# A change to a kernel

A Trainium2 kernel in Tile for eight cores. Each change is traced through the code before it is run; then its result is given, and at the end why.

## The inputs

From the reference program:

~~~python
kernel_name = 'mk_conv_preact_d2_conv_nchw96_8468e6'
~~~

The reference program's inputs, by name, type and shape, before any split over the cores:

~~~text
x: bfloat16 [4, 96, 256, 256]
L0_conv_Wq: bfloat16 [96, 96]
L0_conv_bq: bfloat16 [96]
L0_conv_Wk: bfloat16 [96, 96]
L0_conv_bk: bfloat16 [96]
L0_conv_Wv: bfloat16 [96, 96]
L0_conv_bv: bfloat16 [96]
L0_conv_Wp: bfloat16 [96, 96]
L0_conv_bp: bfloat16 [96]
L0_conv_lepe_w: bfloat16 [96, 1, 3, 3]
L0_conv_lepe_b: bfloat16 [96]
L1_conv_in_proj_w: bfloat16 [192, 96]
L1_conv_conv_w: bfloat16 [96, 1, 3, 3]
L1_conv_conv_b: bfloat16 [96]
L1_conv_x_proj_w: bfloat16 [2, 8, 96]
L1_conv_dt_proj_w: bfloat16 [2, 96, 6]
L1_conv_dt_proj_b: bfloat16 [2, 96]
L1_conv_A_logs: bfloat16 [192, 1]
L1_conv_Ds: bfloat16 [192]
L1_conv_out_norm_w: bfloat16 [96]
L1_conv_out_norm_b: bfloat16 [96]
L1_conv_out_proj_w: bfloat16 [96, 96]
L1_conv_scale_w: bfloat16 [1, 96, 1, 1]
~~~

## The kernel

This version passes the check below. Parts that the changes do not touch are left out, as marked.

~~~python
import concourse.bass as bass
from concourse import mybir
from concourse.libnrt import ArmIdentity, get_dma_mask_from_physical
from concourse.masks import make_identity
BF = mybir.dt.bfloat16
F32 = mybir.dt.float32
U32 = mybir.dt.uint32
ACT = mybir.ActivationFunctionType
OP = mybir.AluOpType
AX = mybir.AxisListType
ds = bass.ds
C = 96
NB = 16
BW = 2048
NS = 8
SW = 4096
GROUP = [list(range(8))]
PHYS = {ArmIdentity(k, n=128).logical: k for k in range(128)}
TAPS = [(4, 0, 0)] + [(3 * (a + 1) + (b + 1), a, b) for a in (-1, 0, 1) for b in (-1, 0, 1) if (a, b) != (0, 0)]
def input_shard_spec():
    return {"x": (("core_a", "core_b"), None, "hbm", None)}
def _ap(t):
    return t.ap() if hasattr(t, "ap") and callable(getattr(t, "ap")) else t
def kernel(tc, ins, outs):
    nc = tc.nc
# ... lines 26 to 31 left out
    wp = wp_cm.__enter__()
    xf = [wp.tile([C, BW], BF, name=f"xf{i}") for i in range(NB)]
    xw_loc = [nc.dram_tensor(f"xw_loc{p}", [128, 6144], BF) for p in range(4)]
    xw_all = nc.dram_tensor("xw_all", [4, 8, 128, 6144], BF)
    ctxd = [nc.dram_tensor(f"ctxd{t}", [128, 6144], BF) for t in range(4)]
    bcd = [nc.dram_tensor(f"bcd{i}", [16, 512], BF) for i in range(NB)]
    szd = [nc.dram_tensor(f"szd{i}", [C, BW], BF) for i in range(NB)]
    dld = [nc.dram_tensor(f"dld{i}", [C, BW], BF) for i in range(NB)]
    dbd = [nc.dram_tensor(f"dbd{i}", [C, BW], BF) for i in range(NB)]
    ydd = [nc.dram_tensor(f"ydd{i}", [C, BW], BF) for i in range(12)]
    oall = [nc.dram_tensor(f"oall{i}", [8, C, BW], BF) for i in range(NB)]
    sums = wp.tile([C, 2], F32, name="sums")
    ident = wp.tile([128, 128], BF, name="ident")
    Gm = wp.tile([C, C], F32, name="Gm")
    for i in range(NB):
        nc.sync.dma_start(out=xf[i][:], in_=x[0, :, ds(8 * i + par * (120 - 16 * i), 8), :].rearrange("c h w -> c (h w)"))
    def ld(name, ap, shape):
        t = wp.tile(shape, BF, name=name)
        nc.sync.dma_start(out=t[:], in_=ap)
        return t
    def col(name, key):
        return ld(name, ins[key].rearrange("(c o) -> c o", o=1), [C, 1])
    make_identity(nc, ident[:])
    l0_cm = tc.sbuf_pool(name="l0", bufs=1)
    l0 = l0_cm.__enter__()
    wt = [l0.tile([C, 32, 64], BF, name=f"q{i}") for i in range(NB)]
    dg = [[l0.tile([128, 128], BF, name=f"dg{t}_{k}") for k in range(3)] for t in range(4)]
    idx = [[[l0.tile([128, 1], U32, name=f"ix{t}_{k}_{h}") for h in range(2)] for k in range(3)] for t in range(4)]
# ... lines 60 to 65 left out
    tapw = wp.tile([C, 2, 9], BF, name="tapw")
    nc.sync.dma_start(out=tapw[:, 0, :], in_=ins["L1_conv_conv_w"].rearrange("c o a b -> c (o a b)"))
    Win = ld("Win", ins["L1_conv_in_proj_w"].rearrange("(h o) c -> o h c", h=2), [C, 2, C])
    cb = col("cb", "L1_conv_conv_b")
# ... lines 70 to 72 left out
    xp6 = wp.tile([6, 2, C], BF, name="xp6")
    dtT = wp.tile([6, 2, C], BF, name="dtT")
    xpT = wp.tile([C, 2, 2], BF, name="xpT")
    dtb = wp.tile([C, 2], BF, name="dtb")
    alog = wp.tile([C, 2], BF, name="alog")
    dsk = wp.tile([C, 2], BF, name="dsk")
    for d, sel in ((0, par), (1, npar)):
        xpw = ins["L1_conv_x_proj_w"][ds(sel, 1), :, :]
        nc.sync.dma_start(out=xp6[:, d, :], in_=xpw[:, 0:6, :].rearrange("o r c -> (o r) c"))
        nc.sync.dma_start(out=xpT[:, d, :], in_=xpw[:, 6:8, :].rearrange("o r c -> c (o r)"))
        nc.sync.dma_start(out=dtT[:, d, :], in_=ins["L1_conv_dt_proj_w"][ds(sel, 1), :, :].rearrange("o c r -> (o r) c"))
# ... lines 84 to 86 left out
    mhalf = wp.tile([C, 1], F32, name="mhalf")
    nc.gpsimd.memset(mhalf[:], -0.5)
    def gn_finish(tag, every, psp):
        pr = wp.tile([C, 2, 2], F32, name=f"pr{tag}")
        nc.vector.tensor_copy(pr[:], every[:, ds(base, 2), :])
        tot = wp.tile([C, 2], F32, name=f"tot{tag}")
        nc.vector.tensor_tensor(tot[:], pr[:, 0, :], pr[:, 1, :], OP.add)
        ps = psp.tile([C, 2], F32, name="gnp")
        nc.tensor.matmul(ps[:], Gm[:], tot[:], start=True, stop=True)
        me = wp.tile([C, 2], F32, name=f"me{tag}")
        nc.vector.tensor_copy(me[:], ps[:])
        v = wp.tile([C, 1], F32, name=f"v{tag}")
# ... lines 99 to 101 left out
        rs = wp.tile([C, 1], F32, name=f"rs{tag}")
        nc.gpsimd.tensor_tensor(rs[:], v[:], mhalf[:], OP.pow)
        nb = wp.tile([C, 1], F32, name=f"nb{tag}")
        nc.vector.scalar_tensor_tensor(nb[:], me[:, 0:1], -1.0, rs[:], OP.mult, OP.mult)
        return rs, nb
    ev1 = wp.tile([C, 8, 2], F32, name="ev1")
    mxf = l0.tile([C, 512], BF, name="mxf")
    def maxpool(i, pool):
        xv = xf[i][:].rearrange("c (r f) -> c r f", r=8)
        m1 = pool.tile([C, 4, 256], BF, name="m1", bufs=2)
        nc.vector.tensor_tensor(m1[:], xv[:, 0:4, :], xv[:, 4:8, :], OP.max)
        nc.vector.tensor_tensor(m1[:, 0:2, :], m1[:, 0:2, :], m1[:, 2:4, :], OP.max)
        nc.vector.tensor_tensor(m1[:, 0, :], m1[:, 0, :], m1[:, 1, :], OP.max)
        nc.vector.tensor_reduce(mxf[:, i * 32:(i + 1) * 32], m1[:, 0, :].rearrange("c (w k) -> c w k", k=8), AX.X, OP.max)
    NM = 3
    with tc.sbuf_pool(name="p1", bufs=2) as p1, tc.psum_pool(name="pg1", bufs=1) as pg:
        Pg = p1.tile([32, 32, 3], BF, name="Pg", bufs=1)
        nc.vector.tensor_copy(Pg[:], ident[:32, :32].rearrange("p (a o) -> p a o", o=1).to_broadcast([32, 32, 3]))
        pgv = Pg[:].rearrange("p a b -> p (a b)")
        psg = pg.tile([C, C], F32, name="gmp")
        nc.tensor.matmul(psg[:], pgv, pgv, start=True, stop=True)
        nc.vector.tensor_scalar(Gm[:], psg[:], 1.0 / (3 * 65536.0), None, OP.mult)
        AB = (1, 4, 6, 9, 11, 14)
        ND = NB - len(AB)
        bst = p1.tile([C, ND * 4, 6], F32, name="bst", bufs=1)
        acc = p1.tile([C, 2, len(AB)], F32, name="acc", bufs=1)
        jd = 0
        for i in range(NB):
            if i in AB:
                j = AB.index(i)
                jk = p1.tile([C, BW], BF, name="jk")
                nc.scalar.activation(jk[:], xf[i][:], ACT.Identity, accum_out=acc[:, 0, j:j + 1])
                jk = p1.tile([C, BW], BF, name="jk")
# ... lines 135 to 139 left out
        mv = p1.tile([C, 2], F32, name="mv")
        nc.vector.bn_aggr(mv[:], bst[:])
        a2 = p1.tile([C, 2], F32, name="a2")
        nc.vector.tensor_reduce(a2[:], acc[:], AX.X, OP.add)
        m2 = p1.tile([C, 1], F32, name="m2")
# ... lines 145 to 153 left out
    with tc.sbuf_pool(name="s2", bufs=1) as s2:
        dall = s2.tile([C, 8, 2, 512], BF, name="dall")
        d32 = s2.tile([C, 512], F32, name="d32")
        dsl = s2.tile([C, 2, 512], BF, name="dsl")
        def norm1(i):
            o = wt[i][:].rearrange("c w (r k) -> c r w k", r=8)
            v = xf[i][:].rearrange("c (r w k) -> c r w k", r=8, k=8)
            if i % 4 == 2:
                nc.scalar.activation(o, v, ACT.Identity, scale=rs1[:], bias=nb1[:])
            else:
                eng = nc.gpsimd if i % 4 == 3 else nc.vector
                eng.tensor_scalar(o, v, rs1[:], nb1[:], OP.mult, OP.add)
            nc.sync.dma_start(out=xw_loc[i // 4][(i % 4) * 32:(i % 4) * 32 + 32, :].rearrange("n (c p) -> c n p", c=C), in_=wt[i][:])
        with tc.collective(replica_groups=GROUP, shared_outs=[dall[:], xw_all[:, :, :, :]], sems=5) as cc:
            def piece(p):
                for i in range(4 * p, 4 * p + 4):
                    norm1(i)
                inc = cc.remote_dma_broadcast_einops(xw_all[p], xw_loc[p][:, :], remote_sem=cc.sems[1 + p], repeat="R n f -> S R n f")
                cc.wait_inc(cc.sems[1 + p], inc, acquire=[xw_all[p]])
# ... lines 173 to 182 left out
        with tc.psum_pool(name="pw", bufs=2) as pw, tc.sbuf_pool(name="sw", bufs=1) as sw:
            def tr(name, src, scale=None):
                ps = pw.tile([C, C], BF, name="trp")
                nc.tensor.transpose(ps[:], src, ident[:C, :C])
                t = wp.tile([C, C], BF, name=name)
                nc.vector.tensor_copy(t[:], ps[:])
                return t
            def mm(name, lhsT, rhs, shape, scale=1.0, dt=BF):
                ps = pw.tile(shape, F32, name="mmp")
                nc.tensor.matmul(ps[:], lhsT, rhs, start=True, stop=True)
                t = wp.tile(shape, dt, name=name)
                nc.vector.tensor_scalar(t[:], ps[:], scale, None, OP.mult)
                return t
            WqT, WkT, WvT = tr("WqT", Wq[:]), tr("WkT", Wk[:]), tr("WvT", Wv[:])
            sc = float(C) ** -0.5
# ... lines 198 to 200 left out
            bsum = sw.tile([C, 1], BF, name="bsum")
            nc.vector.tensor_tensor(bsum[:], bv[:], lb[:], OP.add)
            bout = mm("bout", Wp[:], bsum[:], [C, 1], 1.0, F32)
            nc.vector.tensor_tensor(bout[:], bout[:], bp[:], OP.add)
            lepf = sw.tile([C, 9], F32, name="lepf")
            nc.vector.tensor_copy(lepf[:], lepw[:])
            taps = sw.tile([C, 9], F32, name="taps")
            nc.vector.tensor_copy(tapw[:, 1, :], tapw[:, 0, ::-1])
            nc.vector.tensor_copy(taps[:], tapw[:, ds(par, 1), :].rearrange("c o t -> c (o t)"))
            Lt = wp.tile([C, 9, C], BF, name="Lt")
            Ct = wp.tile([C, 9, C], BF, name="Ct")
            for t in range(9):
                nc.vector.tensor_scalar(Lt[:, t, :], Wp[:], lepf[:, t:t + 1], None, OP.mult)
                tmp = sw.tile([C, C], BF, name="ctmp", bufs=2)
                nc.vector.tensor_scalar(tmp[:], Win[:, 0, :], taps[:, t:t + 1], None, OP.mult)
                ps = pw.tile([C, C], BF, name="trp")
                nc.tensor.transpose(ps[:], tmp[:], ident[:C, :C])
                nc.vector.tensor_copy(Ct[:, t, :], ps[:])
            WzT = tr("WzT", Win[:, 1, :])
            tmp = sw.tile([C, C], BF, name="wos")
            nc.vector.tensor_scalar(tmp[:], Wo[:], scw[:], None, OP.mult)
            WoT = tr("WoT", tmp[:])
            Wd = [mm(f"Wd{d}", xp6[:, d, :], dtT[:, d, :], [C, C]) for d in range(2)]
            LBC = wp.tile([C, 4 * 16], BF, name="LBC")
            nc.vector.memset(LBC[:], 0.0)
            for q in range(4):
                nc.vector.tensor_copy(LBC[:, q * 4:q * 4 + 17 * 3 + 1:17], xpT[:, q // 2, q % 2:q % 2 + 1].to_broadcast([C, 4]))
            C96 = wp.tile([C, C], BF, name="C96")
            nc.vector.tensor_scalar(C96[:], ident[:C, :C], 96.0, -1.0, OP.mult, OP.add)
            dsum = wp.tile([C, 1], F32, name="dsum")
            nc.vector.tensor_tensor(dsum[:], dsk[:, 0:1], dsk[:, 1:2], OP.add)
            Ev = wp.tile([C, 16], BF, name="Ev")
            nc.vector.memset(Ev[:], 0.0)
            nc.vector.memset(Ev[:, 0:16:5], 1.0)
            Eb = wp.tile([4, 4, C], BF, name="Eb")
            nc.vector.tensor_copy(Eb[:], ident[:4, :4].rearrange("p (a o) -> p a o", o=1).to_broadcast([4, 4, C]))
            negA = wp.tile([C, 2], F32, name="negA")
            nc.scalar.activation(negA[:], alog[:], ACT.Exp)
            nc.vector.tensor_scalar(negA[:], negA[:], -1.0, None, OP.mult)
            cbf = wp.tile([C, 1], F32, name="cbf")
            nc.vector.tensor_copy(cbf[:], cb[:])
            dtbf = wp.tile([C, 2], F32, name="dtbf")
            nc.vector.tensor_copy(dtbf[:], dtb[:])
            onwf = sw.tile([C, 2], F32, name="onwf")
            nc.vector.tensor_copy(onwf[:, 0:1], onw[:])
            nc.vector.tensor_copy(onwf[:, 1:2], onb[:])
            WoTw = wp.tile([C, C], BF, name="WoTw")
            nc.vector.tensor_scalar(WoTw[:], WoT[:], onwf[:, 0:1], None, OP.mult)
            WoTb = wp.tile([C, C], BF, name="WoTb")
            nc.vector.tensor_scalar(WoTb[:], WoT[:], onwf[:, 1:2], None, OP.mult)
        with tc.psum_pool(name="ps2", bufs=2) as ps2:
            def topk(t):
                S = s2.tile([128, 4096], F32, name="S", bufs=1)
                for blk in range(8):
                    pp, rh = blk // 2, blk % 2
                    ps = ps2.tile([128, 512], F32, name="sps")
                    for n, (a, b) in enumerate(((0, 0), (0, 1), (1, 0))):
                        nc.tensor.matmul(ps[:], dsl[:, a, t * 128:(t + 1) * 128], dall[:, rh * 4:rh * 4 + 4, b, pp * 128:pp * 128 + 128], start=n == 0, stop=n == 2)
                    nc.scalar.activation(S[:, blk * 512:(blk + 1) * 512], ps[:], ACT.Copy)
                v8 = s2.tile([128, 8], F32, name="v8", bufs=2)
                i8 = s2.tile([128, 8], U32, name="i8", bufs=2)
                nc.vector.max(v8[:], S[:])
                nc.vector.max_index(i8[:], v8[:], S[:])
                nm = s2.tile([128, 1], F32, name="nm", bufs=2)
                nc.vector.tensor_scalar(nm[:], v8[:, 0:1], -1.0, None, OP.mult)
                w3 = s2.tile([128, 3], F32, name="w3", bufs=2)
                nc.scalar.activation(w3[:], v8[:, 0:3], ACT.Exp, bias=nm[:])
                ws = s2.tile([128, 1], F32, name="ws", bufs=2)
# ... lines 269 to 275 left out
            def lepe(i):
                for u in range(4):
                    xu = wt[i][:, u * 8:(u + 1) * 8, :].rearrange("c w (r k) -> c r w k", r=8)
                    L = ps2.tile([C, 8, 8, 8], F32, name="L", bufs=3)
# ... lines 280 to 285 left out
                    Q = ps2.tile([C, 8, 64], F32, name="Q")
# ... lines 287 to 292 left out
    acc2 = wp.tile([C, 2, NB], F32, name="acc2")
    table = xw_all[:, :, :, :].rearrange("a r n (h f) -> (a r n h) f", h=2)
    with tc.sbuf_pool(name="s4", bufs=2) as s4, tc.psum_pool(name="ps4", bufs=1) as ps4:
        CS, CT, ST, SG = {}, {}, {}, {}
        def gather(t, h):
            Gk = []
            for k in range(3):
                g = s4.tile([128, 3072], BF, name=f"G{k}", bufs=1)
                nc.gpsimd.indirect_dma_start(out=g[:], out_offset=None, in_=table, in_offset=bass.IndirectOffsetOnAxis(ap=idx[t][k][h][:, :1], axis=0))
                Gk.append(g)
            CS[t, h] = (Gk, s4.tile([128, 3072], BF, name="cs", bufs=1))
        def context(t, h, b):
            Gk, cs = CS[t, h]
            ps = ps4.tile([128, 512], F32, name="cp")
            for k in range(3):
                nc.tensor.matmul(ps[:], dg[t][k][:], Gk[k][:, b * 512:(b + 1) * 512], start=k == 0, stop=k == 2)
            nc.scalar.activation(cs[:, b * 512:(b + 1) * 512], ps[:], ACT.Copy)
            if b == 5:
                nc.sync.dma_start(out=ctxd[t][:, h * 3072:(h + 1) * 3072], in_=cs[:])
        def load_ctx(i):
            ctx = s4.tile([C, 32, 64], BF, name="ctx", bufs=2)
            nc.sync.dma_start(out=ctx[:], in_=ctxd[i // 4][(i % 4) * 32:(i % 4) * 32 + 32, :].rearrange("n (c p) -> c n p", c=C))
            CT[i] = ctx
        def scores(u):
            i, w0 = u // 2, (u % 2) * 16
            ctx = CT[i]
            S = ps4.tile([128, 8, 64], F32, name="S", bufs=2)
# ... lines 320 to 322 left out
            mx = s4.tile([128, 8], F32, name="mx")
            nc.vector.tensor_reduce(mx[:], S[:], AX.X, OP.max)
            E = s4.tile([128, 8, 64], F32, name="E")
            nc.vector.tensor_tensor(E[:], S[:], mx[:].rearrange("p (a o) -> p a o", o=1).to_broadcast([128, 8, 64]), OP.subtract)
            Eb16 = s4.tile([128, 8, 64], BF, name="Eb16")
            nc.scalar.activation(Eb16[:], E[:], ACT.Exp)
            vsb = s4.tile([128, 8, C], BF, name="vsb", bufs=3)
            for m4 in range(2):
                V = ps4.tile([128, 4, C], F32, name="V")
# ... lines 332 to 336 left out
        def weights(u):
            Eb16 = ST[u][0]
            sm = s4.tile([128, 8], F32, name="sm")
            nc.vector.tensor_reduce(sm[:], Eb16[:], AX.X, OP.add)
            nc.vector.reciprocal(sm[:], sm[:])
            at = s4.tile([128, 8, 64], BF, name="at")
            nc.gpsimd.tensor_tensor(at[:], Eb16[:], sm[:].rearrange("p (a o) -> p a o", o=1).to_broadcast([128, 8, 64]), OP.mult)
            ST[u][2] = at
        def transp(u):
            at = ST[u][2]
            aT = ps4.tile([128, 4, 128], BF, name="aT")
            for g in range(4):
                nc.tensor.transpose(aT[:, g, :], at[:, 2 * g:2 * g + 2, :].rearrange("p a k -> p (a k)"), ident[:])
            aTs = s4.tile([128, 4, 128], BF, name="aTs")
            nc.vector.tensor_copy(aTs[:], aT[:])
            ST[u].append(aTs)
        def apply(u):
            i, h2 = u // 2, u % 2
            _, vsb, _, aTs = ST.pop(u)
            if h2 == 0:
                SG[i] = s4.tile([C, 2, BW], BF, name="sg")
            for pa in range(2):
                av = ps4.tile([C, 8, 64], F32, name=f"av{pa}")
# ... lines 360 to 365 left out
        def finish(i):
            nc.scalar.activation(xf[i][:], SG[i][:, ds(par, 1), :].rearrange("c o f -> c (o f)"), ACT.Identity, accum_out=acc2[:, 0, i:i + 1])
            nc.scalar.activation(SG[i][:, 1, :], SG[i][:, 0, :], ACT.Square, accum_out=acc2[:, 1, i:i + 1])
# ... lines 369 to 375 left out
        NU = 2 * NB
        for k in range(NU + 4):
# ... lines 378 to 398 left out
            if k % 2 == 1 and 0 <= (k - 4) // 2 < NB and k >= 4:
                finish((k - 4) // 2)
    l0_cm.__exit__(None, None, None)
    sums2 = wp.tile([C, 2], F32, name="sums2")
    nc.vector.tensor_reduce(sums2[:], acc2[:], AX.X, OP.add)
    ev2 = wp.tile([C, 8, 2], F32, name="ev2")
    l1_cm = tc.sbuf_pool(name="l1", bufs=1)
    l1 = l1_cm.__enter__()
    hal = l1.tile([C, 8, 256], BF, name="hal")
    with tc.collective(replica_groups=GROUP, shared_outs=[ev2[:], hal[:]], sems=2) as cc:
        inc = cc.remote_dma_broadcast_einops(ev2[:], sums2[:], remote_sem=cc.sems[0], repeat="R p f -> S p R f")
        inc2 = cc.remote_dma_broadcast_einops(hal[:], xf[NB - 1][:, 7 * 256:], remote_sem=cc.sems[1], repeat="R p f -> S p R f")
        cc.wait_inc(cc.sems[0], inc, acquire=[ev2[:]])
        cc.wait_inc(cc.sems[1], inc2, acquire=[hal[:]])
    with tc.psum_pool(name="pg2", bufs=1) as pg:
        rs2, nb2 = gn_finish("2", ev2, pg)
    hrow = l1.tile([C, 256], BF, name="hrow")
    nc.vector.tensor_copy(hrow[:], hal[:, ds(base + npar, 1), ::-1].rearrange("c o f -> c (o f)"))
    def norm2(o, i):
        nc.vector.tensor_scalar(o, i, rs2[:], nb2[:], OP.mult, OP.add)
    NRES = 4
    yd = [l1.tile([C, BW], BF, name=f"yd{i}") for i in range(NRES)]
    hfin = wp.tile([C, 1], F32, name="hfin")
    with tc.sbuf_pool(name="a1", bufs=2) as a1, tc.psum_pool(name="pa1", bufs=2) as pa1:
        xnt = [a1.tile([C, 10, 258], BF, name=f"xnt{k}", bufs=1) for k in range(3)]
        for k in range(3):
            nc.gpsimd.memset(xnt[k][:], 0.0)
        us, xns, dl, e1 = {}, {}, {}, {}
        hp = [None]
        def norm(i):
            xn = xnt[i % 3]
            xns[i] = xn
            with tc.high_priority():
                norm2(xn[:, 1:9, 1:257], xf[i][:].rearrange("c (r f) -> c r f", r=8))
                if i > 0:
                    norm2(xn[:, 0, 1:257], xf[i - 1][:, 7 * 256:])
                norm2(xn[:, 9, 1:257], xf[i + 1][:, 0:256] if i < NB - 1 else hrow[:])
            us[i] = a1.tile([C, BW], BF, name="u", bufs=4)
        def conv(i, b, between=(), after=0):
            xn = xns[i]
            U = pa1.tile([C, 1024], F32, name="U", bufs=3)
            between = list(between)
            for hf in range(2):
                r0 = 4 * b + 2 * hf
                for n, (t, a, bb) in enumerate(TAPS):
                    nc.tensor.matmul(U[:, hf * 512:hf * 512 + 512].rearrange("c (r f) -> c r f", r=2), Ct[:, t, :], xn[:, r0 + 1 + a:r0 + 3 + a, 1 + bb:257 + bb], start=n == 0, stop=n == 8)
                    if between and 9 * hf + n >= after:
                        between.pop(0)()
            return lambda: nc.scalar.activation(us[i][:, b * 1024:(b + 1) * 1024], U[:], ACT.Silu, bias=cbf[:])
        def gate(i, b):
            xn = xns[i]
            Z = pa1.tile([C, 1024], F32, name="U", bufs=3)
            for hf in range(2):
                r0 = 4 * b + 2 * hf
                nc.tensor.matmul(Z[:, hf * 512:hf * 512 + 512].rearrange("c (r f) -> c r f", r=2), WzT[:], xn[:, r0 + 1:r0 + 3, 1:257], start=True, stop=True)
            def evac():
                sz = a1.tile([C, 1024], BF, name="sz", bufs=4)
                nc.scalar.activation(sz[:], Z[:], ACT.Silu)
                nc.sync.dma_start(out=szd[i][:, b * 1024:(b + 1) * 1024], in_=sz[:])
            return evac
        def rows(i):
            u = us[i]
            bcp = pa1.tile([16, 512], F32, name="D")
            for j in range(4):
                nc.tensor.matmul(bcp[:], LBC[:, j * 16:(j + 1) * 16], u[:, j * 512:(j + 1) * 512], start=j == 0, stop=j == 3)
            bcs = a1.tile([16, 512], BF, name="bcs")
            nc.scalar.activation(bcs[:], bcp[:], ACT.Copy)
            nc.sync.dma_start(out=bcd[i][:, :], in_=bcs[:])
        def delta(i, b, d, hf):
            u = us[i]
            if hf == 0:
                dl[i, b, d] = a1.tile([C, 1024], BF, name=f"dl{d}", bufs=5 if d == 0 else 4)
            t = dl[i, b, d]
            o = b * 1024 + hf * 512
            D = pa1.tile([C, 512], F32, name="D")
            nc.tensor.matmul(D[:], Wd[d][:], u[:, o:o + 512], start=True, stop=True)
            nc.scalar.activation(t[:, hf * 512:hf * 512 + 512], D[:], ACT.Softplus, bias=dtbf[:, d:d + 1])
            if hf == 1:
                e = a1.tile([C, 1024], BF, name=f"e{d}", bufs=4 if d == 0 else 3)
                (nc.gpsimd if d else nc.vector).tensor_tensor(e[:], t[:], u[:, b * 1024:(b + 1) * 1024], OP.mult)
                e1[i, b, d] = e
                if d == 1:
                    nc.sync.dma_start(out=dld[i][:, b * 1024:(b + 1) * 1024], in_=t[:])
        def scan0(i, b):
            sl = slice(b * 1024, (b + 1) * 1024)
            bt = []
            for q in range(3):
                t = a1.tile([C, 1024], BF, name=f"bc{q}", bufs=2)
                nc.sync.dma_start(out=t[:], in_=bcd[i][q * 4 + 2 * b:q * 4 + 2 * b + 2, :].rearrange("(o j) n -> o (j n)", o=1).to_broadcast([C, 1024]))
                bt.append(t)
            dA = a1.tile([C, 1024], F32, name="dA", bufs=4)
            nc.scalar.activation(dA[:], dl[i, b, 0][:], ACT.Exp, scale=negA[:, 0:1])
            e0 = e1[i, b, 0]
            nc.vector.tensor_tensor(e0[:], e0[:], bt[0][:], OP.mult)
            h = a1.tile([C, 1024], BF, name="h")
            nc.vector.tensor_tensor_scan(h[:], dA[:], e0[:], 0.0 if hp[0] is None else hp[0][:, 1023:1024], OP.mult, OP.add)
            hp[0] = h
            if i < NRES:
                y, ysl = yd[i], sl
            else:
                y, ysl = a1.tile([C, 1024], BF, name="ysp"), slice(0, 1024)
            t0 = bt[1]
            nc.vector.tensor_tensor(t0[:], h[:], bt[1][:], OP.mult)
            nc.vector.scalar_tensor_tensor(y[:, ysl], us[i][:, sl], dsum[:], t0[:], OP.mult, OP.add)
            if i >= NRES:
                nc.sync.dma_start(out=ydd[i - NRES][:, sl], in_=y[:, ysl])
            f1 = e1[i, b, 1]
            nc.gpsimd.tensor_tensor(f1[:], f1[:], bt[2][:], OP.mult)
            nc.sync.dma_start(out=dbd[i][:, sl], in_=f1[:])
        with tc.manual_schedule(engines={mybir.EngineType.PE, mybir.EngineType.Activation}):
            norm(0)
            norm(1)
            for s in range(NS + 1):
                P = [(2 * s - 2 + i, b) for i in range(2) for b in range(2)] if s else []
                work = [(lambda i=i, b=b, d=d, hf=hf: delta(i, b, d, hf)) for i, b in P for d in range(2) for hf in range(2)]
                if s < NS:
                    c0 = conv(2 * s, 0, work[:9], 9)
                    c1 = conv(2 * s, 1, work[9:])
                    c2 = conv(2 * s + 1, 0)
                else:
                    for w in work:
                        w()
                for i, b in P:
                    scan0(i, b)
                if s < NS:
                    c0()
                    c1()
                    c2()
                    gs = [gate(2 * s, 0), gate(2 * s, 1)]
                    for g in gs:
                        g()
                    if s + 1 < NS:
                        norm(2 * s + 2)
                    rows(2 * s)
                    conv(2 * s + 1, 1)()
                    gs = [gate(2 * s + 1, 0), gate(2 * s + 1, 1)]
                    for g in gs:
                        g()
# ... lines 537 to 540 left out
    hev = wp.tile([C, 8, 1], F32, name="hev")
    with tc.collective(replica_groups=GROUP, shared_outs=[hev[:]], sems=1) as cc:
        inc = cc.remote_dma_broadcast_einops(hev[:], hfin[:], remote_sem=cc.sems[0], repeat="R p f -> S p R f")
        cc.wait_inc(cc.sems[0], inc, acquire=[hev[:]])
    hin0 = wp.tile([C, 1], F32, name="hin0")
    nc.vector.tensor_copy(hin0[:], hev[:, ds(base + npar, 1), :].rearrange("c o f -> c (o f)"))
    with tc.sbuf_pool(name="b1", bufs=2) as b1, tc.psum_pool(name="pb1", bufs=2) as pb1, tc.collective(
        replica_groups=GROUP, shared_outs=[o[:, :, :] for o in oall], sems=NB
    ) as cc:
        nc.scalar.preload_act_table_set("natural_log_exp_and_others")
        eps4 = b1.tile([4, 1], F32, name="eps4", bufs=1)
        nc.vector.memset(eps4[:], 1e-5)
        L, T1, YC, RR = {}, {}, {}, {}
        hb = [hin0, 0]
        def load(i):
            d = b1.tile([C, BW], BF, name="dl")
            nc.scalar.dma_start(out=d[:], in_=dld[i][:, :])
            e = b1.tile([C, BW], BF, name="db")
            nc.scalar.dma_start(out=e[:], in_=dbd[i][:, :])
            z = b1.tile([C, BW], BF, name="sz", bufs=4)
            nc.scalar.dma_start(out=z[:], in_=szd[i][:, :])
            c = b1.tile([4, 512], BF, name="c1r")
            nc.scalar.dma_start(out=c[:], in_=bcd[i][12:16, :])
            if i < NRES:
                y = yd[i]
            else:
                y = b1.tile([C, BW], BF, name="yl")
                nc.scalar.dma_start(out=y[:], in_=ydd[i - NRES][:, :])
            L[i] = (d, e, z, c, y)
        def scan(i):
            d, e, z, c, y = L[i]
            for b in (1, 0):
                sl = slice(b * 1024, (b + 1) * 1024)
                dA = b1.tile([C, 1024], F32, name="dA")
                nc.scalar.activation(dA[:], d[:, sl], ACT.Exp, scale=negA[:, 1:2])
                h = b1.tile([C, 1024], BF, name="h", bufs=5)
                nc.vector.tensor_tensor_scan(h[:, ::-1], dA[:, ::-1], e[:, sl][:, ::-1], hb[0][:, 0:1], OP.mult, OP.add)
                hn = b1.tile([C, 1], F32, name="hn")
                nc.vector.tensor_copy(hn[:], h[:, 0:1])
                hb[0] = hn
                for hf in range(2):
                    j = 2 * b + hf
                    Cp = pb1.tile([C, 512], F32, name="Cp")
                    nc.tensor.matmul(Cp[:], Eb[:4, j, :], c[:], start=True, stop=True)
                    nc.vector.tensor_tensor(h[:, hf * 512:hf * 512 + 512], h[:, hf * 512:hf * 512 + 512], Cp[:], OP.mult)
                T1[i, b] = h
        def center(i):
            y = L[i][4]
            yc = b1.tile([C, BW], BF, name="yc")
            YC[i] = yc
            var = pb1.tile([4, 512], F32, name="var", bufs=1)
            for j in range(4):
                b, hf = j // 2, j % 2
                sl = slice(j * 512, (j + 1) * 512)
                Y = pb1.tile([C, 512], F32, name="Y")
                nc.tensor.matmul(Y[:], C96[:], y[:, sl], start=True, stop=False)
                nc.tensor.matmul(Y[:], C96[:], T1[i, b][:, hf * 512:hf * 512 + 512], start=False, stop=True)
                nc.scalar.activation(yc[:, sl], Y[:], ACT.Copy, scale=1.0 / C)
                sq = b1.tile([C, 512], BF, name="sq")
                nc.gpsimd.tensor_tensor(sq[:], yc[:, sl], yc[:, sl], OP.mult)
                nc.tensor.matmul(var[:], Ev[:, j * 4:j * 4 + 4], sq[:], start=j == 0, stop=j == 3)
            vs = b1.tile([4, 512], F32, name="vs", bufs=1)
            nc.scalar.activation(vs[:], var[:], ACT.Ln, scale=1.0 / C, bias=eps4[:])
            rr = b1.tile([4, 512], BF, name="rr")
            nc.scalar.activation(rr[:], vs[:], ACT.Exp, scale=-0.5)
            RR[i] = rr
        def project(i):
            yc, z = YC[i], L[i][2]
            nc.vector.tensor_tensor(yc[:], yc[:], z[:], OP.mult)
            oo = b1.tile([C, 2, BW], BF, name="oo", bufs=2)
            for j in range(4):
                sl = slice(j * 512, (j + 1) * 512)
                R = pb1.tile([C, 512], F32, name="R", bufs=1)
                nc.tensor.matmul(R[:], Eb[:4, j, :], RR[i][:], start=True, stop=True)
                nc.vector.tensor_tensor(yc[:, sl], yc[:, sl], R[:], OP.mult)
                O = pb1.tile([C, 512], F32, name="O")
                nc.tensor.matmul(O[:], ident[:C, :C], xf[i][:, sl], start=True, stop=False)
                nc.tensor.matmul(O[:], WoTb[:], z[:, sl], start=False, stop=False)
                nc.tensor.matmul(O[:], WoTw[:], yc[:, sl], start=False, stop=True)
                nc.scalar.activation(oo[:, 0, sl], O[:], ACT.Copy)
            nc.gpsimd.tensor_copy(oo[:, 1, :], oo[:, 0, ::-1])
            nc.sync.dma_start(out=out[0, :, 8 * i:8 * i + 8, :].rearrange("c h w -> c (h w)"), in_=oo[:, 0, :])
            for arm in tc.SwitchCoreId([mybir.EngineType.Pool], n=128):
                r = arm.logical % 8
                root = PHYS[arm.logical - r]
                if r:
                    to = ArmIdentity(root, n=128).pa
                    cc.remote_dma(oall[i][r], oo[:, r % 2, :], remote_sem=cc.sems[i], pid=to.pnc, routing_id=to.rid, dma_engine_mask=get_dma_mask_from_physical(int(arm), root))
                else:
                    if i == NB - 1:
                        cc.wait_entry_barrier(synchronizes=[oall[i][:, :, :]])
                    n = sum(bin(get_dma_mask_from_physical(PHYS[arm.logical + q], root)).count("1") for q in range(1, 8))
                    cc.wait_inc(cc.sems[i], n, acquire=[oall[i][:, :, :]])
        def store(i):
            for arm in tc.SwitchCoreId([mybir.EngineType.SP], n=128):
                if arm.logical % 8 == 0:
                    for R_ in range(1, 8):
                        b_, hf = R_ // 2, R_ % 2
                        r0 = 8 * i if hf == 0 else 128 + 8 * (NB - 1 - i)
                        nc.sync.dma_start(out=out[b_, :, r0:r0 + 8, :].rearrange("c h w -> c (h w)"), in_=oall[i][R_])
        load(NB - 1)
        for k in range(NB + 3):
            if k + 1 < NB:
                load(NB - 1 - (k + 1))
            if k < NB:
                scan(NB - 1 - k)
            if 0 <= k - 1 < NB:
                center(NB - 1 - (k - 1))
            if 0 <= k - 2 < NB:
                project(NB - 1 - (k - 2))
            if 0 <= k - 3 < NB:
                store(NB - 1 - (k - 3))
    l1_cm.__exit__(None, None, None)
    wp_cm.__exit__(None, None, None)
~~~

## The check

Each version is built for the chip and then run in the instruction-level simulator with its race detector on. The run must end, and the outputs must be finite and agree with the reference within bounds. A version can fail by a data race, a semaphore race, a deadlock, NaN or inf, wrong values, a read of memory that it has not written, or a refusal by the build. The simulator fills memory that was never written with NaN and refuses most reads of bytes that still belong to an earlier tile. Tile gives a tile its slot at its first write; tiles of one tag take their slots in the order in which the code first writes them, while other ready work may be reordered; a deadlock over slots is found when the kernel is built.

## Change 1, to the kernel above

~~~diff
--- before.py
+++ after.py
@@ -14,6 +14,7 @@
 BW = 2048
 NS = 8
 SW = 4096
+NRES = 6
 GROUP = [list(range(8))]
 PHYS = {ArmIdentity(k, n=128).logical: k for k in range(128)}
 TAPS = [(4, 0, 0)] + [(3 * (a + 1) + (b + 1), a, b) for a in (-1, 0, 1) for b in (-1, 0, 1) if (a, b) != (0, 0)]
@@ -34,11 +35,9 @@
     xw_loc = [nc.dram_tensor(f"xw_loc{p}", [128, 6144], BF) for p in range(4)]
     xw_all = nc.dram_tensor("xw_all", [4, 8, 128, 6144], BF)
     ctxd = [nc.dram_tensor(f"ctxd{t}", [128, 6144], BF) for t in range(4)]
-    bcd = [nc.dram_tensor(f"bcd{i}", [16, 512], BF) for i in range(NB)]
-    szd = [nc.dram_tensor(f"szd{i}", [C, BW], BF) for i in range(NB)]
-    dld = [nc.dram_tensor(f"dld{i}", [C, BW], BF) for i in range(NB)]
-    dbd = [nc.dram_tensor(f"dbd{i}", [C, BW], BF) for i in range(NB)]
-    ydd = [nc.dram_tensor(f"ydd{i}", [C, BW], BF) for i in range(12)]
+    bcd = [nc.dram_tensor(f"bcd{i}", [8, 512], BF) for i in range(NB)]
+    ud = [nc.dram_tensor(f"ud{i}", [C, BW], BF) for i in range(NB)]
+    ydd = [nc.dram_tensor(f"ydd{i}", [C, BW], BF) for i in range(NB - NRES)]
     oall = [nc.dram_tensor(f"oall{i}", [8, C, BW], BF) for i in range(NB)]
     sums = wp.tile([C, 2], F32, name="sums")
     ident = wp.tile([128, 128], BF, name="ident")
@@ -221,10 +220,13 @@
             nc.vector.tensor_scalar(tmp[:], Wo[:], scw[:], None, OP.mult)
             WoT = tr("WoT", tmp[:])
             Wd = [mm(f"Wd{d}", xp6[:, d, :], dtT[:, d, :], [C, C]) for d in range(2)]
-            LBC = wp.tile([C, 4 * 16], BF, name="LBC")
+            LBC = wp.tile([C, 4 * 8], BF, name="LBC")
             nc.vector.memset(LBC[:], 0.0)
-            for q in range(4):
-                nc.vector.tensor_copy(LBC[:, q * 4:q * 4 + 17 * 3 + 1:17], xpT[:, q // 2, q % 2:q % 2 + 1].to_broadcast([C, 4]))
+            for q in range(2):
+                nc.vector.tensor_copy(LBC[:, q * 4:q * 4 + 9 * 3 + 1:9], xpT[:, 0, q:q + 1].to_broadcast([C, 4]))
+            XBC = wp.tile([C, 2, C], BF, name="XBC")
+            for q in range(2):
+                nc.vector.tensor_copy(XBC[:, q, :], xpT[:, 1, q:q + 1].to_broadcast([C, C]))
             C96 = wp.tile([C, C], BF, name="C96")
             nc.vector.tensor_scalar(C96[:], ident[:C, :C], 96.0, -1.0, OP.mult, OP.add)
             dsum = wp.tile([C, 1], F32, name="dsum")
@@ -416,7 +418,6 @@
     nc.vector.tensor_copy(hrow[:], hal[:, ds(base + npar, 1), ::-1].rearrange("c o f -> c (o f)"))
     def norm2(o, i):
         nc.vector.tensor_scalar(o, i, rs2[:], nb2[:], OP.mult, OP.add)
-    NRES = 4
     yd = [l1.tile([C, BW], BF, name=f"yd{i}") for i in range(NRES)]
     hfin = wp.tile([C, 1], F32, name="hfin")
     with tc.sbuf_pool(name="a1", bufs=2) as a1, tc.psum_pool(name="pa1", bufs=2) as pa1:
@@ -445,50 +446,38 @@
                     if between and 9 * hf + n >= after:
                         between.pop(0)()
             return lambda: nc.scalar.activation(us[i][:, b * 1024:(b + 1) * 1024], U[:], ACT.Silu, bias=cbf[:])
-        def gate(i, b):
-            xn = xns[i]
-            Z = pa1.tile([C, 1024], F32, name="U", bufs=3)
-            for hf in range(2):
-                r0 = 4 * b + 2 * hf
-                nc.tensor.matmul(Z[:, hf * 512:hf * 512 + 512].rearrange("c (r f) -> c r f", r=2), WzT[:], xn[:, r0 + 1:r0 + 3, 1:257], start=True, stop=True)
-            def evac():
-                sz = a1.tile([C, 1024], BF, name="sz", bufs=4)
-                nc.scalar.activation(sz[:], Z[:], ACT.Silu)
-                nc.sync.dma_start(out=szd[i][:, b * 1024:(b + 1) * 1024], in_=sz[:])
-            return evac
         def rows(i):
             u = us[i]
-            bcp = pa1.tile([16, 512], F32, name="D")
+            bcp = pa1.tile([8, 512], F32, name="D")
             for j in range(4):
-                nc.tensor.matmul(bcp[:], LBC[:, j * 16:(j + 1) * 16], u[:, j * 512:(j + 1) * 512], start=j == 0, stop=j == 3)
-            bcs = a1.tile([16, 512], BF, name="bcs")
+                nc.tensor.matmul(bcp[:], LBC[:, j * 8:(j + 1) * 8], u[:, j * 512:(j + 1) * 512], start=j == 0, stop=j == 3)
+            bcs = a1.tile([8, 512], BF, name="bcs")
             nc.scalar.activation(bcs[:], bcp[:], ACT.Copy)
             nc.sync.dma_start(out=bcd[i][:, :], in_=bcs[:])
-        def delta(i, b, d, hf):
+            nc.sync.dma_start(out=ud[i][:, :], in_=u[:])
+        def delta(i, b, hf):
             u = us[i]
             if hf == 0:
-                dl[i, b, d] = a1.tile([C, 1024], BF, name=f"dl{d}", bufs=5 if d == 0 else 4)
-            t = dl[i, b, d]
+                dl[i, b] = a1.tile([C, 1024], BF, name="dl", bufs=5)
+            t = dl[i, b]
             o = b * 1024 + hf * 512
             D = pa1.tile([C, 512], F32, name="D")
-            nc.tensor.matmul(D[:], Wd[d][:], u[:, o:o + 512], start=True, stop=True)
-            nc.scalar.activation(t[:, hf * 512:hf * 512 + 512], D[:], ACT.Softplus, bias=dtbf[:, d:d + 1])
+            nc.tensor.matmul(D[:], Wd[0][:], u[:, o:o + 512], start=True, stop=True)
+            nc.scalar.activation(t[:, hf * 512:hf * 512 + 512], D[:], ACT.Softplus, bias=dtbf[:, 0:1])
             if hf == 1:
-                e = a1.tile([C, 1024], BF, name=f"e{d}", bufs=4 if d == 0 else 3)
-                (nc.gpsimd if d else nc.vector).tensor_tensor(e[:], t[:], u[:, b * 1024:(b + 1) * 1024], OP.mult)
-                e1[i, b, d] = e
-                if d == 1:
-                    nc.sync.dma_start(out=dld[i][:, b * 1024:(b + 1) * 1024], in_=t[:])
+                e = a1.tile([C, 1024], BF, name="e0", bufs=4)
+                nc.gpsimd.tensor_tensor(e[:], t[:], u[:, b * 1024:(b + 1) * 1024], OP.mult)
+                e1[i, b] = e
         def scan0(i, b):
             sl = slice(b * 1024, (b + 1) * 1024)
             bt = []
-            for q in range(3):
-                t = a1.tile([C, 1024], BF, name=f"bc{q}", bufs=2)
+            for q in range(2):
+                t = a1.tile([C, 1024], BF, name=f"bc{q}", bufs=3)
                 nc.sync.dma_start(out=t[:], in_=bcd[i][q * 4 + 2 * b:q * 4 + 2 * b + 2, :].rearrange("(o j) n -> o (j n)", o=1).to_broadcast([C, 1024]))
                 bt.append(t)
             dA = a1.tile([C, 1024], F32, name="dA", bufs=4)
-            nc.scalar.activation(dA[:], dl[i, b, 0][:], ACT.Exp, scale=negA[:, 0:1])
-            e0 = e1[i, b, 0]
+            nc.scalar.activation(dA[:], dl[i, b][:], ACT.Exp, scale=negA[:, 0:1])
+            e0 = e1[i, b]
             nc.vector.tensor_tensor(e0[:], e0[:], bt[0][:], OP.mult)
             h = a1.tile([C, 1024], BF, name="h")
             nc.vector.tensor_tensor_scan(h[:], dA[:], e0[:], 0.0 if hp[0] is None else hp[0][:, 1023:1024], OP.mult, OP.add)
@@ -502,18 +491,15 @@
             nc.vector.scalar_tensor_tensor(y[:, ysl], us[i][:, sl], dsum[:], t0[:], OP.mult, OP.add)
             if i >= NRES:
                 nc.sync.dma_start(out=ydd[i - NRES][:, sl], in_=y[:, ysl])
-            f1 = e1[i, b, 1]
-            nc.gpsimd.tensor_tensor(f1[:], f1[:], bt[2][:], OP.mult)
-            nc.sync.dma_start(out=dbd[i][:, sl], in_=f1[:])
         with tc.manual_schedule(engines={mybir.EngineType.PE, mybir.EngineType.Activation}):
             norm(0)
             norm(1)
             for s in range(NS + 1):
                 P = [(2 * s - 2 + i, b) for i in range(2) for b in range(2)] if s else []
-                work = [(lambda i=i, b=b, d=d, hf=hf: delta(i, b, d, hf)) for i, b in P for d in range(2) for hf in range(2)]
+                work = [(lambda i=i, b=b, hf=hf: delta(i, b, hf)) for i, b in P for hf in range(2)]
                 if s < NS:
-                    c0 = conv(2 * s, 0, work[:9], 9)
-                    c1 = conv(2 * s, 1, work[9:])
+                    c0 = conv(2 * s, 0, work, 5)
+                    c1 = conv(2 * s, 1)
                     c2 = conv(2 * s + 1, 0)
                 else:
                     for w in work:
@@ -524,16 +510,10 @@
                     c0()
                     c1()
                     c2()
-                    gs = [gate(2 * s, 0), gate(2 * s, 1)]
-                    for g in gs:
-                        g()
                     if s + 1 < NS:
                         norm(2 * s + 2)
                     rows(2 * s)
                     conv(2 * s + 1, 1)()
-                    gs = [gate(2 * s + 1, 0), gate(2 * s + 1, 1)]
-                    for g in gs:
-                        g()
                     if s + 1 < NS:
                         norm(2 * s + 3)
                     rows(2 * s + 1)
@@ -547,77 +527,120 @@
     with tc.sbuf_pool(name="b1", bufs=2) as b1, tc.psum_pool(name="pb1", bufs=2) as pb1, tc.collective(
         replica_groups=GROUP, shared_outs=[o[:, :, :] for o in oall], sems=NB
     ) as cc:
-        nc.scalar.preload_act_table_set("natural_log_exp_and_others")
         eps4 = b1.tile([4, 1], F32, name="eps4", bufs=1)
         nc.vector.memset(eps4[:], 1e-5)
-        L, T1, YC, RR = {}, {}, {}, {}
+        L, Z, DL, T1, YC, RR, OO = {}, {}, {}, {}, {}, {}, {}
         hb = [hin0, 0]
         def load(i):
-            d = b1.tile([C, BW], BF, name="dl")
-            nc.scalar.dma_start(out=d[:], in_=dld[i][:, :])
-            e = b1.tile([C, BW], BF, name="db")
-            nc.scalar.dma_start(out=e[:], in_=dbd[i][:, :])
-            z = b1.tile([C, BW], BF, name="sz", bufs=4)
-            nc.scalar.dma_start(out=z[:], in_=szd[i][:, :])
-            c = b1.tile([4, 512], BF, name="c1r")
-            nc.scalar.dma_start(out=c[:], in_=bcd[i][12:16, :])
+            u = b1.tile([C, BW], BF, name="u", bufs=3)
+            nc.sync.dma_start(out=u[:], in_=ud[i][:, :])
             if i < NRES:
                 y = yd[i]
             else:
                 y = b1.tile([C, BW], BF, name="yl")
-                nc.scalar.dma_start(out=y[:], in_=ydd[i - NRES][:, :])
-            L[i] = (d, e, z, c, y)
+                nc.sync.dma_start(out=y[:], in_=ydd[i - NRES][:, :])
+            xn = b1.tile([C, BW], BF, name="xz")
+            norm2(xn[:], xf[i][:])
+            L[i] = (u, y, xn)
+        def gate(i):
+            xn = L[i][2]
+            Z[i] = b1.tile([C, BW], BF, name="sz", bufs=3)
+            for j in range(4):
+                sl = slice(j * 512, (j + 1) * 512)
+                p = pb1.tile([C, 512], F32, name="zd", bufs=3)
+                nc.tensor.matmul(p[:], WzT[:], xn[:, sl], start=True, stop=True)
+                nc.scalar.activation(Z[i][:, sl], p[:], ACT.Silu)
+        def delta1(i):
+            u = L[i][0]
+            for b in (1, 0):
+                d = b1.tile([C, 1024], BF, name="dl", bufs=3)
+                e = b1.tile([C, 1024], BF, name="e1", bufs=3)
+                for hf in range(2):
+                    o = b * 1024 + hf * 512
+                    p = pb1.tile([C, 512], F32, name="zd", bufs=3)
+                    nc.tensor.matmul(p[:], Wd[1][:], u[:, o:o + 512], start=True, stop=True)
+                    nc.scalar.activation(d[:, hf * 512:hf * 512 + 512], p[:], ACT.Softplus, bias=dtbf[:, 1:2])
+                nc.gpsimd.tensor_tensor(e[:], d[:], u[:, b * 1024:(b + 1) * 1024], OP.mult)
+                DL[i, b] = (d, e)
+        def decay(i):
+            nc.scalar.preload_act_table_set("natural_log_exp_and_others")
+            for b in (1, 0):
+                dA = b1.tile([C, 1024], F32, name="dA")
+                nc.scalar.activation(dA[:], DL[i, b][0][:], ACT.Exp, scale=negA[:, 1:2])
+                DL[i, b] += (dA,)
+        def spread(q, i, j):
+            p = pb1.tile([C, 512], F32, name="bc")
+            nc.tensor.matmul(p[:], XBC[:, q, :], L[i][0][:, j * 512:(j + 1) * 512], start=True, stop=True)
+            return p
         def scan(i):
-            d, e, z, c, y = L[i]
             for b in (1, 0):
-                sl = slice(b * 1024, (b + 1) * 1024)
-                dA = b1.tile([C, 1024], F32, name="dA")
-                nc.scalar.activation(dA[:], d[:, sl], ACT.Exp, scale=negA[:, 1:2])
+                _, e, dA = DL.pop((i, b))
+                for hf in range(2):
+                    p = spread(0, i, 2 * b + hf)
+                    nc.vector.tensor_tensor(e[:, hf * 512:hf * 512 + 512], e[:, hf * 512:hf * 512 + 512], p[:], OP.mult)
                 h = b1.tile([C, 1024], BF, name="h", bufs=5)
-                nc.vector.tensor_tensor_scan(h[:, ::-1], dA[:, ::-1], e[:, sl][:, ::-1], hb[0][:, 0:1], OP.mult, OP.add)
+                nc.vector.tensor_tensor_scan(h[:, ::-1], dA[:, ::-1], e[:, ::-1], hb[0][:, 0:1], OP.mult, OP.add)
                 hn = b1.tile([C, 1], F32, name="hn")
                 nc.vector.tensor_copy(hn[:], h[:, 0:1])
                 hb[0] = hn
+                T1[i, b] = h
+        def readout(i):
+            for b in (1, 0):
+                h = T1[i, b]
                 for hf in range(2):
-                    j = 2 * b + hf
-                    Cp = pb1.tile([C, 512], F32, name="Cp")
-                    nc.tensor.matmul(Cp[:], Eb[:4, j, :], c[:], start=True, stop=True)
-                    nc.vector.tensor_tensor(h[:, hf * 512:hf * 512 + 512], h[:, hf * 512:hf * 512 + 512], Cp[:], OP.mult)
-                T1[i, b] = h
+                    p = spread(1, i, 2 * b + hf)
+                    nc.vector.tensor_tensor(h[:, hf * 512:hf * 512 + 512], h[:, hf * 512:hf * 512 + 512], p[:], OP.mult)
         def center(i):
-            y = L[i][4]
-            yc = b1.tile([C, BW], BF, name="yc")
+            y = L[i][1]
+            yc = b1.tile([C, BW], BF, name="yc", bufs=2)
             YC[i] = yc
             var = pb1.tile([4, 512], F32, name="var", bufs=1)
+            sqs = []
+            def vsum(j):
+                nc.tensor.matmul(var[:], Ev[:, j * 4:j * 4 + 4], sqs[j][:], start=j == 0, stop=j == 3)
             for j in range(4):
                 b, hf = j // 2, j % 2
                 sl = slice(j * 512, (j + 1) * 512)
-                Y = pb1.tile([C, 512], F32, name="Y")
+                Y = pb1.tile([C, 512], F32, name="zd", bufs=3)
                 nc.tensor.matmul(Y[:], C96[:], y[:, sl], start=True, stop=False)
                 nc.tensor.matmul(Y[:], C96[:], T1[i, b][:, hf * 512:hf * 512 + 512], start=False, stop=True)
                 nc.scalar.activation(yc[:, sl], Y[:], ACT.Copy, scale=1.0 / C)
-                sq = b1.tile([C, 512], BF, name="sq")
+                sq = b1.tile([C, 512], BF, name="sq", bufs=3)
                 nc.gpsimd.tensor_tensor(sq[:], yc[:, sl], yc[:, sl], OP.mult)
-                nc.tensor.matmul(var[:], Ev[:, j * 4:j * 4 + 4], sq[:], start=j == 0, stop=j == 3)
+                sqs.append(sq)
+            return vsum, var
+        def rstd(i, vsum, var):
+            for j in range(4):
+                vsum(j)
             vs = b1.tile([4, 512], F32, name="vs", bufs=1)
             nc.scalar.activation(vs[:], var[:], ACT.Ln, scale=1.0 / C, bias=eps4[:])
             rr = b1.tile([4, 512], BF, name="rr")
             nc.scalar.activation(rr[:], vs[:], ACT.Exp, scale=-0.5)
             RR[i] = rr
         def project(i):
-            yc, z = YC[i], L[i][2]
+            yc, z = YC[i], Z[i]
             nc.vector.tensor_tensor(yc[:], yc[:], z[:], OP.mult)
             oo = b1.tile([C, 2, BW], BF, name="oo", bufs=2)
+            OO[i] = oo
+            Os = {}
+            def last(j):
+                sl = slice(j * 512, (j + 1) * 512)
+                nc.tensor.matmul(Os[j][:], WoTw[:], yc[:, sl], start=False, stop=True)
+                nc.scalar.activation(oo[:, 0, sl], Os[j][:], ACT.Copy)
             for j in range(4):
                 sl = slice(j * 512, (j + 1) * 512)
-                R = pb1.tile([C, 512], F32, name="R", bufs=1)
+                R = pb1.tile([C, 512], F32, name="bc")
                 nc.tensor.matmul(R[:], Eb[:4, j, :], RR[i][:], start=True, stop=True)
                 nc.vector.tensor_tensor(yc[:, sl], yc[:, sl], R[:], OP.mult)
                 O = pb1.tile([C, 512], F32, name="O")
+                Os[j] = O
                 nc.tensor.matmul(O[:], ident[:C, :C], xf[i][:, sl], start=True, stop=False)
                 nc.tensor.matmul(O[:], WoTb[:], z[:, sl], start=False, stop=False)
-                nc.tensor.matmul(O[:], WoTw[:], yc[:, sl], start=False, stop=True)
-                nc.scalar.activation(oo[:, 0, sl], O[:], ACT.Copy)
+                if j:
+                    last(j - 1)
+            last(3)
+        def send(i):
+            oo = OO[i]
             nc.gpsimd.tensor_copy(oo[:, 1, :], oo[:, 0, ::-1])
             nc.sync.dma_start(out=out[0, :, 8 * i:8 * i + 8, :].rearrange("c h w -> c (h w)"), in_=oo[:, 0, :])
             for arm in tc.SwitchCoreId([mybir.EngineType.Pool], n=128):
@@ -640,15 +663,27 @@
                         nc.sync.dma_start(out=out[b_, :, r0:r0 + 8, :].rearrange("c h w -> c (h w)"), in_=oall[i][R_])
         load(NB - 1)
         for k in range(NB + 3):
+            at = lambda d: NB - 1 - (k - d) if 0 <= k - d < NB else None
             if k + 1 < NB:
-                load(NB - 1 - (k + 1))
-            if k < NB:
-                scan(NB - 1 - k)
-            if 0 <= k - 1 < NB:
-                center(NB - 1 - (k - 1))
-            if 0 <= k - 2 < NB:
-                project(NB - 1 - (k - 2))
-            if 0 <= k - 3 < NB:
-                store(NB - 1 - (k - 3))
+                load(NB - 2 - k)
+            with tc.manual_schedule(engines={mybir.EngineType.PE, mybir.EngineType.Activation}):
+                i0, i1, i2 = at(0), at(1), at(2)
+                if i0 is not None:
+                    gate(i0)
+                    delta1(i0)
+                    decay(i0)
+                if i1 is not None:
+                    readout(i1)
+                    vs_ = center(i1)
+                if i0 is not None:
+                    scan(i0)
+                if i2 is not None:
+                    project(i2)
+                if i1 is not None:
+                    rstd(i1, *vs_)
+            if i2 is not None:
+                send(i2)
+            if at(3) is not None:
+                store(at(3))
     l1_cm.__exit__(None, None, None)
     wp_cm.__exit__(None, None, None)
~~~

### Trace

1. The hunks, in order.
- `NRES = 6` becomes module-wide; `bcd` shrinks to [8,512]; `szd`, `dld` and `dbd` go; `ud` is new; `ydd` has `NB - NRES` = 10 entries.
- `LBC` becomes 4×8 columns with stride 9; `XBC` [C,2,C] is new in `wp`.
- The first pass loses `gate` and direction 1 of `delta` and `scan0`. `rows` also stores `u` to `ud`. Tags `dl`, `e0`, `bc0`, `bc1` change depth, and direction 0's `e` moves to GpSimd.
- `work` now has 8 entries, all passed to `conv(2 * s, 0, work, 5)`.
- The second pass loads on the sync queue and recomputes gate, delta and decay. It uses PSUM tags `zd`, `bc`, `O`, `var`. `center` is split from `rstd`, and `project` from `send`. The loop runs under `manual_schedule` for PE and Activation.

2. Do the `LBC` indices fit? For q=0 the slice `0:28:9` gives 0, 9, 18, 27; for q=1 it gives 4, 13, 22, 31. Both have four entries inside 32 columns. Block j uses columns 8j to 8j+7, and 9j+4q is its column 4q+j, so the row of `bcd` is 4q+j. `scan0` reads `q*4 + 2*b` for two rows: q=1, b=1 gives rows 6 and 7, the last. The memset writes the other entries.

3. Does `XBC` supply the old direction 1 values? Every column of `XBC[:, q, :]` is `xpT[:, 1, q]`, so `spread` puts the dot product with u on all 96 partitions. Formerly q=2 (`xpT[:,1,0]`) multiplied `f1` and rows 12:16 (`xpT[:,1,1]`) multiplied `h`. Now `spread(0,...)` multiplies `e` before the scan and `spread(1,...)` multiplies `h` after it. The values match, with less bf16 rounding.

4. First pass, delta drain. At s=0 `work` is empty. At s=1, pops start when 9*hf+n reaches 5, which leaves 13 chances up to 17 for 8 items, so all run before `scan0`. At s=8 the else branch runs them. Every `dl[i, b]` and `e1[i, b]` therefore exists when `scan0` looks it up.

5. First pass, slots. Stage s makes four `dl` of 5 slots, freed by the Exp and GpSimd multiply of stage s-1. It makes four `e0` of 4, freed by the stage s-1 scans, which need bcd loads and earlier GpSimd and Exp work. `u` has 4: stage s writes the slots of 2s-4 and 2s-3, last read in stage s-1, the new `ud` store included. U is 3×2 banks plus D 2 banks, making 8. Activation order is delta, Exp, then c0 to c2, so no later instruction feeds an earlier one.

6. Who writes the moved reads? `rows(2 * s)` follows c0 and c1, and `rows(2 * s + 1)` follows c2 and `conv(2*s+1,1)()`, so both halves of `u` are written before `ud[i]` is stored. The second pass reads all of `ud[i]`, an access Tile tracks. `ydd` is written and read under `i - NRES`, 0 to 9; `yd` covers 0 to 5. `xz` is `norm2` of `xf[i]`, the same centre pixels that the old gate read from `xn[..., 1:257]`.

7. PSUM in the second pass: `zd` 3, `bc` 2, `var` 1, `O` 2, each [≤C,512] F32 and one bank. The total is 8 of 8. Two O groups are open together, but in separate banks; the Trainium skill (PSUM) says that `first_mm` clears bits only in its own bank. `var` holds one group from vsum(0) to vsum(3), with a first and a last flag.

8. Can `sq`, with `bufs=3`, deadlock? `center` makes four, and all readers now stand in `rstd`, after `scan` and `project`. The fourth write on GpSimd waits for `vsum(0)`. Before it PE runs `spread(0,i0,..)`, needing bc slots freed by vector multiplies by `e`, and the `project` matmuls. That `e` is made by GpSimd in `delta1`, before the sq writes in the code, from `d` and `u` alone. `project(i2)` uses the previous trip's RR and no new GpSimd result. Hence `vsum(0)` runs with sq0, frees it, sq3 is written, and `vsum(3)` follows. There is no cycle.

9. Trips k=0, k=5, k=18.
- k=0: beside the next load, only gate, delta1, decay, and scan from `hin0`.
- k=5: item 5 is gated, 4 read out and centred, 3 projected. `sz` of 3 slots holds 3, 4, 5; item 2 ended at k=4. `yc` holds 3 and 4. `u` holds 4, 5, 6. `h` needs at most 4 of 5. `dA` of 2 waits for the scans of k=4, whose spreads precede on PE. `e1` has 3 slots, so only its second tile waits for one of the same scans. `oo` for item 3 needs item 1's slot, freed by the send of k=3.
- `yl` for item 6 waits for center of item 4, also in k=5, which does not need item 6.
- k=18: all of `i0`, `i1`, `i2` are None and only `store(0)` runs.

10. In-place orders. `hn` copies `h[:, 0:1]` before `readout` overwrites h in the next trip. `yc*z` in `project` comes after the four sq reads of the previous trip. Both pairs touch tracked tiles, for which Tile adds the waits.

11. Queues and cores. Loads now share SP with `store`. On the root, a store waits for Pool's `wait_inc`, fed by the other cores' sends. Those cores do not wait for the root's outputs, so an SP load behind a store is only late. `send` keeps the order oo copy, then remote DMA; semaphores and increments per i are unchanged.

12. Operands. Each vector multiply by `p` or R has one PSUM input, and GpSimd touches SBUF only. PE takes bf16 on both sides. Silu, Softplus and Exp change table sets each trip, and `decay` preloads the set that Ln and Exp share. `DL[i, b] += (dA,)` extends a tuple before the pop in `scan`.

13. SBUF in the second pass, bytes per partition. b1: u 12288, yl 8192, xz 8192, sz 12288, dl 6144, e1 6144, dA 8192, h 10240, yc 8192, sq 3072, vs 2048, rr 2048, oo 16384: 103424, plus about 100 for hn and eps4. l1: yd 24576, hal 4096, hrow 512: 29184. xf: 65536. Sum: 198144. The remaining `wp` tiles on printed lines (Lt and Ct 1728 each, Eb 768, and many of 32 to 384) come to roughly 10 to 12 KB with weights on left-out lines 60 to 86 and 198 to 200. That gives about 210000 against about 208 KiB. It fits by about 3 KB, though the total cannot be closed exactly. In the earlier phases `wp` grows by 384 − 64 = 320.

14. Weighing. Indices, values, slots and banks all close. The riskiest new access is the fourth `sq` write, closed by `vsum(0)` needing only sq0. The remaining doubts are the tight SBUF sum and manual scheduling around the core switches. The forecast is a pass, with a refusal for space as the main alternative.

Verdict before the run: it passes the check (chance of passing: 73 in 100).

### Result

The version passed the check.

## Why change 1 passed

A near version was refused by the build:

~~~text
ValueError: Not enough space for pool "b1" with 109.09375 kb per partition, max_allocated=0 in MemoryType.SB. There was 96.34375 kb per partition left
Pool allocated at kernel.py:586
~~~

From that version to this one:

~~~diff
--- before.py
+++ after.py
@@ -15,5 +15,5 @@
 NS = 8
 SW = 4096
-NRES = 8
+NRES = 6
 GROUP = [list(range(8))]
 PHYS = {ArmIdentity(k, n=128).logical: k for k in range(128)}
@@ -545,5 +545,5 @@
         def gate(i):
             xn = L[i][2]
-            Z[i] = b1.tile([C, BW], BF, name="sz", bufs=4)
+            Z[i] = b1.tile([C, BW], BF, name="sz", bufs=3)
             for j in range(4):
                 sl = slice(j * 512, (j + 1) * 512)
@@ -593,5 +593,5 @@
         def center(i):
             y = L[i][1]
-            yc = b1.tile([C, BW], BF, name="yc", bufs=3)
+            yc = b1.tile([C, BW], BF, name="yc", bufs=2)
             YC[i] = yc
             var = pb1.tile([4, 512], F32, name="var", bufs=1)
~~~

The place that the message names is SBUF at the opening of `b1`, while `wp` (with `xf`) and `l1` (with `yd`) are still held. By the code, `b1` takes 103424 bytes for its large tiles. `eps4` and the two `hn` slots at 32 bytes each add 96, which makes 103520 bytes or 101.09375 KB.

The near version asked for 109.09375 KB and had 96.34375 KB left, so it was short by 12.75 KB. Going from `NRES = 8` to `NRES = 6` drops two `yd` tiles of 4 KB and lifts the space left to 104.34375 KB. `sz` with `bufs=3` and `yc` with `bufs=2` take 4 KB each off `b1`. Together that is 16 KB, leaving 3.25 KB. Any two of the three give at most 12 KB, so all three are needed.

The shallower tags do not stall. `sz` is written by `gate` and last read by `project` two trips later, so three slots cover it. `yc` lives from `center` to `project` of the next trip, so two do. `ydd` is sized `NB - NRES`, so items 6 to 15 spill to ten buffers.

The rule, from the message: a pool must fit in the bytes per partition still free when it is allocated.

On a chip. No chip run of this version is shown, and a pass in the simulator leaves that open.

The trace in hindsight. Step 13 decided it: its 103424 bytes recount exactly, and "It fits by about 3 KB" agrees with the 3.25 KB that the near version's message implies. It rested partly on an estimate of tiles in left-out lines.

Step 1 is false in "Tags `dl`, `e0`, `bc0`, `bc1` change depth": only `bc0` and `bc1` do, from 2 to 3, while direction 0's `dl` keeps 5 slots under a new name and `e0` keeps 4. No later step rests on it.

Step 9 is false in "item 5 is gated, 4 read out and centred, 3 projected": `NB - 1 - (k - d)` at k=5 gives items 10, 11 and 12. Its slot counts hold if the numbers are taken as places in the descending order.

Step 11 is false in "a store waits for Pool's `wait_inc`": the call executes nothing by default, and the store's own read of `oall` waits for the count.

The result settles the doubts about space and manual scheduling in the build and simulator.

To carry over. When a change adds tags to a late pool or keeps more tiles resident, add up that pool in bytes together with every pool still open. For each depth cut to make it fit, check that the remaining slots cover the trips from first write to last read.
